# A change to a kernel

A Trainium2 kernel in raw Bass. Each change is traced through the code before it is run; then its result is given, and at the end why.

## The inputs

The reference program's inputs, by name, type and shape:

~~~text
x: float32 [8, 512, 256]
cond_1024: float32 [8, 256]
L0_cond_router_W: float32 [512, 8]
L0_cond_router_bias: float32 [8]
L0_cond_w1: float32 [256, 512]
L0_cond_w3: float32 [256, 512]
L0_cond_w2: float32 [512, 256]
L0_cond_W1e: float32 [8, 256, 256]
L0_cond_W2e: float32 [8, 256, 256]
L1_cond_Wxz: float32 [256, 256]
L1_cond_bxz: float32 [256]
L1_cond_Whz: float32 [256, 256]
L1_cond_bhz: float32 [256]
L1_cond_Wxr: float32 [256, 256]
L1_cond_bxr: float32 [256]
L1_cond_Whr: float32 [256, 256]
L1_cond_bhr: float32 [256]
L1_cond_Wxh: float32 [256, 256]
L1_cond_bxh: float32 [256]
L1_cond_Whh: float32 [256, 256]
L1_cond_bhh: float32 [256]
L1_cond_Whq: float32 [256, 256]
L1_cond_bhq: float32 [256]
~~~

## The kernel

This version passes the check below.

~~~python
import concourse.bass as bass
from concourse import mybir
from contextlib import ExitStack
def moe_then_gru(nc, x, cond, router_w, router_b, w1, w3, w2, we1, we2,
                 wxz, bxz, whz, bhz, wxr, bxr, whr, bhr, wxh, bxh, whh, bhh, whq, bhq, out):
    F32 = mybir.dt.float32
    ALU = mybir.AluOpType
    ACT = mybir.ActivationFunctionType
    AX = mybir.AxisListType
    B, T, C = x.shape
    P = 128
    TS = P // B
    NT = T // TS
    KC = C // P
    HS = w1.shape[1]
    NE = we1.shape[0]
    HE = we1.shape[2]
    NSH = HS // P
    NUP = NSH + NE
    NDN = 1 + NE
    NG = 4
    GW = C // NG
    Q = 32
    NI = GW // Q
    GATES = 3
    RW = GATES * GW
    TOP_K = 2
    HALF = TS // 2
    ctx = ExitStack()
    with ctx:
        def sb(name, shape):
            return ctx.enter_context(nc.sbuf_tensor(name, shape, F32))
        def sem(name):
            return ctx.enter_context(nc.semaphore(name))
        x_all = sb("x_all", [P, NT, C])
        xT_all = sb("xT_all", [P, NT, KC, P])
        cond_tok = sb("cond_tok", [P, C])
        condT = sb("condT", [P, KC, P])
        rw_sb = sb("rw_sb", [P, 2 * KC, NE])
        rbias = sb("rbias", [P, NE])
        w1_sb = sb("w1_sb", [P, KC, HS])
        w3_sb = sb("w3_sb", [P, KC, HS])
        w2_sb = sb("w2_sb", [P, NSH, C])
        we1_sb = sb("we1_sb", [P, NE, KC, HE])
        we2_sb = sb("we2_sb", [P, NE, HE // P, C])
        raw = [sb(f"raw{i}", [P, KC, C]) for i in range(7)]
        ordered = {r: sb(f"ordered{r}", [P, KC, C]) for r in (1, 3, 5, 6)}
        wxT = sb("wxT", [P, KC, NG, GATES, GW])
        whT = sb("whT", [P, GATES, NI, C])
        wqT = sb("wqT", [P, NI, C])
        bias_x = sb("bias_x", [P, NG, GATES, GW])
        bias_h = sb("bias_h", [P, NG, GATES, GW])
        bias_q = sb("bias_q", [P, C])
        ident = sb("ident", [P, P])
        zeros = sb("zeros", [P, RW])
        rank = sb("rank", [P, NE])
        logits = sb("logits", [P, NT, NE])
        rbase = sb("rbase", [P, NE])
        score = sb("score", [P, NT, NE])
        sel = sb("sel", [P, NT, NE])
        hit = sb("hit", [P, NT, NE])
        first = sb("first", [P, NT, NE])
        mask = sb("mask", [P, NT, NE])
        gates_all = sb("gates_all", [P, NT, NE])
        best = sb("best", [P, NT])
        den = sb("den", [P, NT])
        rden = sb("rden", [P, NT])
        okay = sb("okay", [P, NT])
        xT_cur = sb("xT_cur", [P, KC, P])
        x_cur = sb("x_cur", [P, C])
        gates_cur = sb("gates_cur", [P, NE])
        sig = sb("sig", [P, 2, P])
        silu = sb("silu", [P, 2, P])
        hid = sb("hid", [P, NUP, 2 * P])
        acc = sb("acc", [P, C])
        x1_cur = sb("x1_cur", [P, C])
        x1T = sb("x1T", [P, KC, P])
        xproj = sb("xproj", [P, NG, RW])
        xs = sb("xs", [P, TS, RW])
        state = sb("state", [P, 2, NI, Q])
        h0_rows = sb("h0_rows", [P, NI, Q])
        t_r = sb("t_r", [P, NI, Q])
        t_z = sb("t_z", [P, NI, Q])
        t_h = sb("t_h", [P, NI, Q])
        rh = sb("rh", [P, NI, Q])
        rhT = sb("rhT", [P, NI, Q])
        zs = sb("zs", [P, NI, Q])
        cand = sb("cand", [P, NI, Q])
        hist = sb("hist", [P, TS, NI, Q])
        yst = sb("yst", [P, NI, P])
        x_res = sb("x_res", [P, C])
        y_bias = sb("y_bias", [P, C])
        y_out = sb("y_out", [P, C])
        bank = [ctx.enter_context(nc.psum_tensor(f"bank{i}", [P, 512], F32)) for i in range(8)]
        r_ps, zc_ps = bank[0], bank[1]
        up_ps = bank[2:4]
        dn_ps = bank[4:6]
        xp_ps = bank[6]
        misc = bank[7]
        tr_ps = bank[2:6]
        by_token = nc.dram_tensor("gate_inputs_by_token", [P, NG, RW], F32, kind="Internal").ap()
        ld_x = sem("ld_x")
        ld_router = sem("ld_router")
        ld_gru = sem("ld_gru")
        ld_bias = sem("ld_bias")
        ld_w13 = sem("ld_w13")
        ld_w2 = sem("ld_w2")
        ld_we1 = sem("ld_we1")
        ld_we2 = sem("ld_we2")
        ident0 = sem("ident0")
        ident_ready = sem("ident_ready")
        consts_ready = sem("consts_ready")
        ordered_done = sem("ordered_done")
        tr_done = sem("tr_done")
        tr_act = sem("tr_act")
        tr_dve = sem("tr_dve")
        logits_done = sem("logits_done")
        logits_ready = sem("logits_ready")
        score_ready = sem("score_ready")
        gates_ready = sem("gates_ready")
        dve_setup = sem("dve_setup")
        bias_ready = sem("bias_ready")
        xT_loaded = sem("xT_loaded")
        xg_loaded = sem("xg_loaded")
        up_done = sem("up_done")
        sig_done = sem("sig_done")
        silu_done = sem("silu_done")
        shared_ready = sem("shared_ready")
        gelu_ready = sem("gelu_ready")
        dn_done = sem("dn_done")
        acc_done = sem("acc_done")
        x1_done = sem("x1_done")
        x1_stored = sem("x1_stored")
        x1T_done = sem("x1T_done")
        x1T_ready = sem("x1T_ready")
        xp_done = sem("xp_done")
        xp_ready = sem("xp_ready")
        xp_stored = sem("xp_stored")
        xs_first = sem("xs_first")
        xs_second = sem("xs_second")
        bits_set = sem("bits_set")
        seeded_r = sem("seeded_r")
        seeded_zc = sem("seeded_zc")
        hT_ready = sem("hT_ready")
        r_done = sem("r_done")
        z_done = sem("z_done")
        c_done = sem("c_done")
        tr_ready = sem("tr_ready")
        tz_ready = sem("tz_ready")
        th_ready = sem("th_ready")
        rh_done = sem("rh_done")
        rhT_ready = sem("rhT_ready")
        cand_done = sem("cand_done")
        state_done = sem("state_done")
        yst_ready = sem("yst_ready")
        y_done = sem("y_done")
        x_res_loaded = sem("x_res_loaded")
        y_bias_done = sem("y_bias_done")
        y_ready = sem("y_ready")
        out_stored = sem("out_stored")
        XG = NT * KC // 4
        WORDER = [(0, "x", 0), (2, "x", 1), (4, "x", 2), (1, "h", 0), (3, "h", 1), (5, "h", 2), (6, "q", 0)]
        WSCALE = {"x": [1.0, 1.0, 1.0], "h": [0.5, 0.5, 0.25], "q": [0.5]}
        WGROUPS = [(r, kind, gate, k) for r, kind, gate in WORDER for k in range(KC)]
        NTR = XG + 1 + len(WGROUPS)
        gru_w = [wxr, whr, wxz, whz, wxh, whh, whq]
        gate_bx = [bxr, bxz, bxh]
        gate_bh = [bhr, bhz, bhh]
        LDX, LDR, LDG = 16 * B, 16 * (2 + B), 16 * (7 + NG)
        LDB = 16 * (2 * GATES * 1 + 1)
        def evacuate(m):
            src = tr_ps[m % 4]
            if m < XG:
                n = 4 // KC
                return xT_all[:, m * n:(m + 1) * n, :, :].rearrange("p n k t -> p (n k t)"), src[:, 0:512], 1.0
            if m == XG:
                return condT[:, :, :].rearrange("p k t -> p (k t)"), src[:, 0:C], 1.0
            _, kind, gate, k = WGROUPS[m - XG - 1]
            s = WSCALE[kind][gate]
            if kind == "x":
                return wxT[:, k, :, gate, :], src[:, 0:C].rearrange("p (j n) -> p j n", j=NG), s
            if kind == "h":
                return whT[:, gate, k, :], src[:, 0:C], s
            return wqT[:, k, :], src[:, 0:C], s
        XP_STEP = 2
        Y_STEP = XP_STEP + KC * GATES
        DN_GAP1 = {10: [(0, 0)], 11: [(1, 0)], 12: [(2, 0)], 13: [(3, 1)], 14: [(5, 0)], 15: [(6, 1)]}
        DN_GAP2 = {6: [("shared", 0)], 7: [("shared", 1)], 8: [("shared", 2)], 9: [("shared", 3)],
                   10: [(0, 1)], 11: [(1, 1)], 12: [(2, 1), (3, 0)], 13: [(4, 0), (4, 1)],
                   14: [(5, 1), (6, 0)], 15: [(7, 0), (7, 1)]}
        ADD_GAP1 = {10: 0, 11: 1, 12: 2, 13: 3, 14: 5, 15: 6}
        ADD_GAP2 = {13: 4, 15: 7}
        def stages(n):
            return 0 <= n < NT, n + 2 < NT, 0 <= n + 1 < NT, 0 <= n - 1 < NT
        def iterations(eng, body):
            for n in (-2, -1, 0, 1):
                body(n, *stages(n), n + 3 < NT)
            with eng.Fori(2, NT - 3) as i:
                body(i, True, True, True, True, True)
            for n in range(NT - 3, NT + 1):
                body(n, *stages(n), n + 3 < NT)
        def above(n, least):
            return n >= least if isinstance(n, int) else True
        block = ctx.enter_context(nc.Block())
        @block.sync
        def _(sp):
            for b in range(B):
                sp.dma_start(x_all[b * TS:(b + 1) * TS, :, :],
                             x[b, :, :].rearrange("(n t) c -> t n c", t=TS)).then_inc(ld_x, 16)
            sp.dma_start(rw_sb[:, :, :], router_w.rearrange("(k p) e -> p k e", p=P)).then_inc(ld_router, 16)
            sp.dma_start(rbias[:, :], router_b.rearrange("(a e) -> a e", a=1).to_broadcast([P, NE])).then_inc(ld_router, 16)
            for b in range(B):
                sp.dma_start(cond_tok[b * TS:(b + 1) * TS, :],
                             cond[b:b + 1, :].to_broadcast([TS, C])).then_inc(ld_router, 16)
            for r in range(7):
                sp.dma_start(raw[r][:, :, :], gru_w[r].rearrange("(o p) c -> p o c", p=P)).then_inc(ld_gru, 16)
            sp.wait_ge(consts_ready, 1)
            for j in range(NG):
                sp.dma_start(h0_rows[Q * j:Q * j + B, :, :], cond[:, GW * j:GW * (j + 1)].rearrange("b (i q) -> b i q", i=NI)).then_inc(ld_gru, 16)
            sp.dma_start(w1_sb[:, :, :], w1.rearrange("(k p) h -> p k h", p=P)).then_inc(ld_w13, 16)
            sp.dma_start(w3_sb[:, :, :], w3.rearrange("(k p) h -> p k h", p=P)).then_inc(ld_w13, 16)
            sp.dma_start(we1_sb[:, :, :, :], we1.rearrange("e (k p) h -> p e k h", p=P)).then_inc(ld_we1, 16)
            sp.dma_start(w2_sb[:, :, :], w2.rearrange("(k p) c -> p k c", p=P)).then_inc(ld_w2, 16)
            sp.dma_start(we2_sb[:, :, :, :], we2.rearrange("e (k p) c -> p e k c", p=P)).then_inc(ld_we2, 16)
            for gate in range(GATES):
                for dst, src in ((bias_x, gate_bx[gate]), (bias_h, gate_bh[gate])):
                    sp.dma_start(dst[:, :, gate, :], src.rearrange("(a j n) -> a j n", a=1, j=NG)
                                 .to_broadcast([P, NG, GW])).then_inc(ld_bias, 16)
            sp.dma_start(bias_q[:, :], bhq.rearrange("(a c) -> a c", a=1).to_broadcast([P, C])).then_inc(ld_bias, 16)
            sp.wait_ge(tr_act, 1)
            sp.dma_start(xT_cur[:, :, :], xT_all[:, 0, :, :]).then_inc(xT_loaded, 16)
            def gate_rows(half, done):
                for j in range(NG):
                    src = by_token[:, j, :].rearrange("(b t) c -> b t c", b=B)[:, half * HALF:(half + 1) * HALF, :]
                    sp.dma_start(xs[Q * j:Q * j + B, half * HALF:(half + 1) * HALF, :], src).then_inc(done, 16)
            def body(n, scan, moe, proj, outs, more):
                if moe:
                    if above(n, -1):
                        sp.wait_ge(x1_done, n + 2)
                    sp.wait_ge(gates_ready, 1)
                    sp.dma_start(x_cur[:, :], x_all[:, bass.ds(n + 2, 1), :].rearrange("p a c -> p (a c)")).then_inc(xg_loaded, 16)
                    sp.dma_start(gates_cur[:, :], gates_all[:, bass.ds(n + 2, 1), :].rearrange("p a c -> p (a c)")).then_inc(xg_loaded, 16)
                if proj:
                    sp.wait_ge(x1_done, n + 2)
                    sp.dma_start(x_all[:, bass.ds(n + 1, 1), :].rearrange("p a c -> p (a c)"), x1_cur[:, :]).then_inc(x1_stored, 16)
                if outs:
                    if above(n, 2):
                        sp.wait_ge(y_ready, n - 1)
                    if not proj:
                        sp.wait_ge(x1_stored, 16 * n)
                    sp.dma_start(x_res[:, :], x_all[:, bass.ds(n - 1, 1), :].rearrange("p a c -> p (a c)")).then_inc(x_res_loaded, 16)
                if proj:
                    sp.wait_ge(xp_ready, GATES * (n + 2))
                    sp.dma_start(by_token, xproj[:, :, :]).then_inc(xp_stored, 16)
                    sp.wait_ge(xp_stored, 16 * (n + 2))
                    gate_rows(0, xs_first)
                if outs:
                    sp.wait_ge(y_ready, n)
                    sp.dma_start(out_tile(n - 1), y_out[:, :]).then_inc(out_stored, 16)
                if more:
                    sp.wait_ge(up_done, NUP * (n + 3))
                    sp.dma_start(xT_cur[:, :, :], xT_all[:, bass.ds(n + 3, 1), :, :].rearrange("p a k t -> p (a k) t")).then_inc(xT_loaded, 16)
                if proj:
                    if scan:
                        sp.wait_ge(seeded_zc, TS * (n + 1))
                    gate_rows(1, xs_second)
            def out_tile(n):
                return out[:, bass.ds(n * TS, TS), :]
            iterations(sp, body)
            sp.wait_ge(out_stored, 16 * NT)
        @block.gpsimd
        def _(pool):
            pool.memset(h0_rows[:, :, :], 0.0).then_inc(ident0, 1)
            pool.memset(ident[:, :], 0.0).then_inc(ident0, 1)
            pool.wait_ge(ident0, 2)
            pool.affine_select(out=ident[:, :], in_=ident[:, :], compare_op=ALU.not_equal, fill=1.0, base=0,
                               pattern=[[-1, P]], channel_multiplier=1).then_inc(ident_ready, 1)
            for e in range(NE):
                pool.memset(rank[:, e:e + 1], float(NE - e)).then_inc(ident0, 1)
            pool.memset(zeros[:, :], 0.0).then_inc(ident0, 1)
            pool.memset(xs[:, :, :], 0.0).then_inc(ident0, 1)
            pool.wait_ge(ident0, 2 + NE + 2)
            pool.drain().then_inc(consts_ready, 1)
            pool.wait_ge(ld_gru, LDG)
            for r, w in ordered.items():
                for o in range(KC):
                    pool.tensor_copy(w[:, o, :].rearrange("p (i j c) -> p i j c", i=NI, j=NG),
                                     raw[r][:, o, :].rearrange("p (j i c) -> p i j c", j=NG, i=NI)).then_inc(ordered_done, 1)
        @block.scalar
        def _(act):
            for m in range(0, NTR, 2):
                act.wait_ge(tr_done, m + 1)
                dst, src, s = evacuate(m)
                act.activation(dst, src, ACT.Copy, scale=s).then_inc(tr_act, 1)
            act.wait_ge(logits_ready, 1)
            act.activation(score[:, :, :], logits[:, :, :], ACT.Sigmoid).then_inc(score_ready, 1)
            def consume_up(n, u):
                ps = up_ps[u % 2]
                act.wait_ge(up_done, NUP * (n + 2) + u + 1)
                if u < NSH:
                    act.activation(sig[:, u % 2, :], ps[:, 0:P], ACT.Tanh, scale=0.5).then_inc(sig_done, 1)
                else:
                    act.activation(hid[:, u, :], ps[:, 0:2 * P], ACT.Gelu).then_inc(gelu_ready, 1)
            def seed(n, s, ps, cols, used, done):
                if s == 0:
                    act.wait_ge(xs_first, 16 * NG * (n + 1))
                if s == HALF:
                    act.wait_ge(xs_second, 16 * NG * (n + 1))
                if isinstance(n, int) and n == 0 and s == 0:
                    act.wait_ge(bits_set, 2)
                    act.wait_ge(consts_ready, 1)
                else:
                    act.wait_ge(used, TS * n + s)
                act.activation(ps[:, 0:cols.stop - cols.start], xs[:, s, cols], ACT.Copy).then_inc(done, 1)
            def seed_r(n, s):
                seed(n, s, r_ps, slice(0, GW), tr_ready, seeded_r)
            def seed_zc(n, s):
                seed(n, s, zc_ps, slice(GW, RW), th_ready, seeded_zc)
            def body(n, scan, moe, proj, outs, more):
                for s in range(TS):
                    after = (n, s + 1) if s + 1 < TS and scan else (n + 1, 0) if s + 1 == TS and proj else None
                    if scan:
                        act.wait_ge(r_done, TS * n + s + 1)
                        act.activation(t_r[:, :, :].rearrange("p i q -> p (i q)"), r_ps[:, 0:GW], ACT.Tanh, scale=0.5).then_inc(tr_ready, 1)
                    if after:
                        seed_r(*after)
                    if scan:
                        act.wait_ge(z_done, TS * n + s + 1)
                        act.activation(t_z[:, :, :].rearrange("p i q -> p (i q)"), zc_ps[:, 0:GW], ACT.Tanh, scale=0.5).then_inc(tz_ready, 1)
                    if outs and s == 0:
                        act.wait_ge(hT_ready, NI * (TS * n + 1))
                        if above(n, 2):
                            act.wait_ge(y_done, n - 1)
                        act.activation(yst[:, :, :].rearrange("p i (b t) -> p i b t", b=B),
                                       hist[:, :, :, 0:B].rearrange("p t i b -> p i b t"), ACT.Copy).then_inc(yst_ready, 1)
                    if moe and 1 <= s <= NUP:
                        consume_up(n, s - 1)
                    if scan:
                        act.wait_ge(c_done, TS * n + s + 1)
                        act.activation(t_h[:, :, :].rearrange("p i q -> p (i q)"), zc_ps[:, GW:2 * GW], ACT.Tanh).then_inc(th_ready, 1)
                    if after:
                        seed_zc(*after)
                    if proj and s == XP_STEP - 1:
                        act.wait_ge(x1T_done, n + 2)
                        act.activation(x1T[:, :, :].rearrange("p k t -> p (k t)"), misc[:, 0:C], ACT.Copy)\
                           .then_inc(x1T_ready, 1)
            iterations(act, body)
        @block.vector
        def _(dve):
            chain = [0]
            def link(ins):
                chain[0] += 1
                ins.then_inc(dve_setup, 1)
                dve.wait_ge(dve_setup, chain[0])
            for m in range(1, NTR, 2):
                dve.wait_ge(tr_done, m + 1)
                dst, src, s = evacuate(m)
                dve.tensor_scalar(dst, src, s, None, ALU.mult).then_inc(tr_dve, 1)
            dve.wait_ge(ld_router, LDR)
            dve.wait_ge(consts_ready, 1)
            dve.wait_ge(logits_done, 1)
            over_tiles = lambda a: a.rearrange("p (a e) -> p a e", a=1).to_broadcast([P, NT, NE])
            over_experts = lambda a: a.rearrange("p (n a) -> p n a", a=1).to_broadcast([P, NT, NE])
            link(dve.tensor_copy(rbase[:, :], misc[:, NT * NE:(NT + 1) * NE]))
            dve.tensor_tensor(logits[:, :, :], misc[:, 0:NT * NE].rearrange("p (n e) -> p n e", e=NE),
                              over_tiles(rbase[:, :]), ALU.add).then_inc(logits_ready, 1)
            dve.wait_ge(score_ready, 1)
            link(dve.tensor_tensor(sel[:, :, :], score[:, :, :], over_tiles(rbias[:, :]), ALU.add))
            for k in range(TOP_K):
                link(dve.tensor_reduce(best[:, :], sel[:, :, :], AX.X, ALU.max))
                link(dve.tensor_tensor(hit[:, :, :], sel[:, :, :], over_experts(best[:, :]), ALU.is_equal))
                link(dve.tensor_tensor(hit[:, :, :], hit[:, :, :], over_tiles(rank[:, :]), ALU.mult))
                link(dve.tensor_reduce(best[:, :], hit[:, :, :], AX.X, ALU.max))
                link(dve.tensor_tensor(first[:, :, :], hit[:, :, :], over_experts(best[:, :]), ALU.is_equal))
                if k == 0:
                    link(dve.tensor_copy(mask[:, :, :], first[:, :, :]))
                    link(dve.scalar_tensor_tensor(sel[:, :, :], first[:, :, :], -1e30, sel[:, :, :], ALU.mult, ALU.add))
                else:
                    link(dve.tensor_tensor(mask[:, :, :], mask[:, :, :], first[:, :, :], ALU.add))
            link(dve.tensor_tensor(score[:, :, :], score[:, :, :], mask[:, :, :], ALU.mult))
            link(dve.tensor_reduce(den[:, :], score[:, :, :], AX.X, ALU.add))
            link(dve.tensor_scalar(okay[:, :], den[:, :], 1e-9, None, ALU.is_gt))
            link(dve.tensor_scalar(rden[:, :], den[:, :], 1e-9, None, ALU.add))
            link(dve.reciprocal(rden[:, :], rden[:, :]))
            link(dve.tensor_tensor(rden[:, :], rden[:, :], okay[:, :], ALU.mult))
            link(dve.tensor_scalar(okay[:, :], okay[:, :], -1.0 / TOP_K, 1.0 / TOP_K, ALU.mult, ALU.add))
            link(dve.tensor_tensor(score[:, :, :], score[:, :, :], over_experts(rden[:, :]), ALU.mult))
            link(dve.tensor_tensor(mask[:, :, :], mask[:, :, :], over_experts(okay[:, :]), ALU.mult))
            dve.tensor_tensor(gates_all[:, :, :], score[:, :, :], mask[:, :, :], ALU.add).then_inc(gates_ready, 1)
            dve.wait_ge(ld_bias, LDB)
            dve.tensor_tensor(bias_x[:, :, :, :], bias_x[:, :, :, :], bias_h[:, :, :, :], ALU.add).then_inc(bias_ready, 1)
            dve.wait_ge(ld_gru, LDG)
            for i in range(NI):
                dve.tensor_scalar(state[:, 0, i, :], h0_rows[:, i, :], 2.0, None, ALU.mult).then_inc(state_done, 1)
            for i in range(NI):
                dve.wait_ge(state_done, i + 1)
                dve.transpose(hist[:, TS - 1, i, :], state[:, 0, i, :]).then_inc(hT_ready, 1)
            def shared_hidden(n, u):
                ps = up_ps[u % 2]
                dve.wait_ge(sig_done, NSH * (n + 2) + u + 1)
                dve.scalar_tensor_tensor(silu[:, u % 2, :], sig[:, u % 2, :], 1.0, ps[:, 0:P], ALU.add, ALU.mult)\
                   .then_inc(silu_done, 1)
                dve.wait_ge(silu_done, NSH * (n + 2) + u + 1)
                dve.tensor_tensor(hid[:, u, 0:P], silu[:, u % 2, :], ps[:, P:2 * P], ALU.mult).then_inc(shared_ready, 1)
            def accumulate(n, g):
                ps = dn_ps[g % 2]
                dve.wait_ge(dn_done, NDN * (n + 2) + g + 1)
                if g == 0:
                    if above(n, -1):
                        dve.wait_ge(x1_done, n + 2)
                    dve.tensor_scalar(acc[:, :], ps[:, 0:C], 0.5, None, ALU.mult).then_inc(acc_done, 1)
                    return
                if g == 1:
                    dve.wait_ge(xg_loaded, 32 * (n + 3))
                dve.wait_ge(acc_done, NDN * (n + 2) + g)
                dve.scalar_tensor_tensor(acc[:, :], ps[:, 0:C], gates_cur[:, g - 1:g], acc[:, :],
                                         ALU.mult, ALU.add).then_inc(acc_done, 1)
            def finish_x1(n):
                dve.wait_ge(acc_done, NDN * (n + 2))
                if above(n, 0):
                    dve.wait_ge(x1T_done, n + 1)
                    dve.wait_ge(x1_stored, 16 * (n + 1))
                dve.scalar_tensor_tensor(x1_cur[:, :], acc[:, :], 1.0 / (1 + TOP_K), x_cur[:, :],
                                         ALU.mult, ALU.add).then_inc(x1_done, 1)
            def add_bias(n, q):
                dve.wait_ge(xp_done, GATES * (n + 1) + q + 1)
                if isinstance(n, int) and n == -1:
                    dve.wait_ge(bias_ready, 1)
                else:
                    dve.wait_ge(xp_stored, 16 * (n + 1))
                    dve.wait_ge(xs_second, 16 * NG * (n + 1))
                    if q == GATES - 1:
                        dve.wait_ge(seeded_zc, TS * n + HALF)
                cols = slice(q * C, (q + 1) * C)
                dve.tensor_tensor(xproj[:, :, :].rearrange("p j c -> p (j c)")[:, cols],
                                  xp_ps[:, 0:C],
                                  bias_x[:, :, :, :].rearrange("p j g c -> p (j g c)")[:, cols],
                                  ALU.add).then_inc(xp_ready, 1)
            def finish_out(n):
                dve.wait_ge(y_done, n)
                if above(n, 2):
                    dve.wait_ge(y_ready, n - 1)
                dve.tensor_tensor(y_bias[:, :], misc[:, C:2 * C], bias_q[:, :], ALU.add).then_inc(y_bias_done, 1)
                dve.wait_ge(y_bias_done, n)
                dve.wait_ge(x_res_loaded, 16 * n)
                if above(n, 2):
                    dve.wait_ge(out_stored, 16 * (n - 1))
                dve.tensor_tensor(y_out[:, :], y_bias[:, :], x_res[:, :], ALU.add).then_inc(y_ready, 1)
            def body(n, scan, moe, proj, outs, more):
                for s in range(TS):
                    old, new = state[:, s % 2, :, :], state[:, (s + 1) % 2, :, :]
                    g = NI * (TS * n + s)
                    if scan:
                        dve.wait_ge(tr_ready, TS * n + s + 1)
                        for i in range(NI):
                            dve.scalar_tensor_tensor(rh[:, i, :], t_r[:, i, :], 1.0, old[:, i, :], ALU.add, ALU.mult)\
                               .then_inc(rh_done, 1)
                        for i in range(NI):
                            dve.wait_ge(rh_done, g + i + 1)
                            dve.transpose(rhT[:, i, :], rh[:, i, :]).then_inc(rhT_ready, 1)
                        dve.wait_ge(tz_ready, TS * n + s + 1)
                        dve.scalar_tensor_tensor(zs[:, :, :], t_z[:, :, :], 1.0, old, ALU.add, ALU.mult)
                    if s == 0 and proj:
                        accumulate(n - 1, NDN - 1)
                        finish_x1(n)
                    if moe and s in ADD_GAP1:
                        accumulate(n, ADD_GAP1[s])
                    if scan:
                        dve.wait_ge(th_ready, TS * n + s + 1)
                        for i in range(NI):
                            dve.scalar_tensor_tensor(cand[:, i, :], t_z[:, i, :], -1.0, t_h[:, i, :], ALU.add, ALU.mult)\
                               .then_inc(cand_done, 1)
                        for i in range(NI):
                            dve.wait_ge(cand_done, g + i + 1)
                            dve.scalar_tensor_tensor(new[:, i, :], zs[:, i, :], 0.5, cand[:, i, :], ALU.mult, ALU.subtract)\
                               .then_inc(state_done, 1)
                        for i in range(NI):
                            dve.wait_ge(state_done, g + NI + i + 1)
                            if s == 0 and i == 0 and outs:
                                dve.wait_ge(yst_ready, n)
                            dve.transpose(hist[:, s, i, :], new[:, i, :]).then_inc(hT_ready, 1)
                    if moe and 1 <= s <= NSH:
                        shared_hidden(n, s - 1)
                    if proj and s >= XP_STEP and (s - XP_STEP) % 2 == 1 and s < Y_STEP:
                        add_bias(n, (s - XP_STEP) // 2)
                    if outs and s == Y_STEP + NI - 1:
                        finish_out(n)
                    if moe and s in ADD_GAP2:
                        accumulate(n, ADD_GAP2[s])
            iterations(dve, body)
        @block.tensor
        def _(pe):
            pe.wait_ge(ident_ready, 1)
            pe.wait_ge(consts_ready, 1)
            for p in (r_ps, zc_ps):
                pe.matmul(p[:, 0:2 * GW], zeros[:, 0:P], zeros[:, 0:2 * GW], start=True, stop=True).then_inc(bits_set, 1)
            def transposes(m):
                if m >= 4:
                    pe.wait_ge(tr_act if m % 2 == 0 else tr_dve, (m - 4) // 2 + 1)
                dst = tr_ps[m % 4]
                if m < XG:
                    blocks = [x_all[:, (4 * m + i) // KC, ((4 * m + i) % KC) * P:((4 * m + i) % KC + 1) * P] for i in range(4)]
                elif m == XG:
                    blocks = [cond_tok[:, k * P:(k + 1) * P] for k in range(KC)]
                else:
                    r, kind, gate, k = WGROUPS[m - XG - 1]
                    blocks = [(raw[r] if kind == "x" else ordered[r])[:, o, k * P:(k + 1) * P] for o in range(KC)]
                for i, blk in enumerate(blocks):
                    last = pe.transpose(dst[:, i * P:(i + 1) * P], blk, ident[:, :])
                last.then_inc(tr_done, 1)
            pe.wait_ge(ld_x, LDX)
            for m in range(XG):
                transposes(m)
            pe.wait_ge(ld_router, LDR)
            transposes(XG)
            pe.wait_ge(ld_gru, LDG)
            pe.wait_ge(ordered_done, len(ordered) * KC)
            for m in range(XG + 1, NTR):
                transposes(m)
            pe.wait_ge(tr_act, XG // 2 + 1)
            pe.wait_ge(tr_dve, XG // 2)
            for k in range(KC):
                pe.matmul(misc[:, NT * NE:(NT + 1) * NE], condT[:, k, :], rw_sb[:, KC + k, :], start=(k == 0), stop=(k == KC - 1))
            for n in range(NT):
                for k in range(KC):
                    last = pe.matmul(misc[:, n * NE:(n + 1) * NE], xT_all[:, n, k, :], rw_sb[:, k, :],
                                     start=(k == 0), stop=(k == KC - 1))
            last.then_inc(logits_done, 1)
            pe.wait_ge(tr_act, (NTR + 1) // 2)
            pe.wait_ge(tr_dve, NTR // 2)
            def up(n, u, half):
                if half == 0:
                    if u == 0:
                        pe.wait_ge(xT_loaded, 16 * (n + 3))
                    if u < 2:
                        if above(n, -1):
                            pe.wait_ge(gelu_ready, NE * (n + 2) + u - 1)
                    elif u - 2 < NSH:
                        pe.wait_ge(shared_ready, NSH * (n + 2) + u - 1)
                    else:
                        pe.wait_ge(gelu_ready, NE * (n + 2) + u - 1 - NSH)
                dst = up_ps[u % 2][:, half * P:(half + 1) * P]
                for k in range(KC):
                    if u < NSH:
                        w = (w1_sb, w3_sb)[half][:, k, u * P:(u + 1) * P]
                    else:
                        w = we1_sb[:, u - NSH, k, half * P:(half + 1) * P]
                    last = pe.matmul(dst, w, xT_cur[:, k, :], start=(k == 0), stop=(k == KC - 1))
                if half == 1:
                    last.then_inc(up_done, 1)
            def down_shared(n, u):
                if u == 0:
                    if above(n, -1):
                        pe.wait_ge(acc_done, NDN * (n + 2))
                pe.wait_ge(shared_ready, NSH * (n + 2) + u + 1)
                last = pe.matmul(dn_ps[0][:, 0:C], hid[:, u, 0:P], w2_sb[:, u, :], start=(u == 0), stop=(u == NSH - 1))
                if u == NSH - 1:
                    last.then_inc(dn_done, 1)
            def down(n, e, k):
                if k == 0:
                    pe.wait_ge(gelu_ready, NE * (n + 2) + e + 1)
                    if e > 0:
                        pe.wait_ge(acc_done, NDN * (n + 2) + e)
                last = pe.matmul(dn_ps[(1 + e) % 2][:, 0:C], hid[:, NSH + e, k * P:(k + 1) * P], we2_sb[:, e, k, :],
                                 start=(k == 0), stop=(k == HE // P - 1))
                if k == HE // P - 1:
                    last.then_inc(dn_done, 1)
            def transpose_x1(n):
                pe.wait_ge(x1_done, n + 2)
                if above(n, 2):
                    pe.wait_ge(y_bias_done, n - 1)
                elif above(n, 0):
                    pe.wait_ge(x1T_ready, n + 1)
                else:
                    pe.wait_ge(logits_ready, 1)
                for k in range(KC):
                    last = pe.transpose(misc[:, k * P:(k + 1) * P], x1_cur[:, k * P:(k + 1) * P], ident[:, :])
                last.then_inc(x1T_done, 1)
            def project(n, q, k):
                if k == 0:
                    if q == 0:
                        pe.wait_ge(x1T_ready, n + 2)
                    if q > 0 or above(n, 0):
                        pe.wait_ge(xp_ready, GATES * (n + 1) + q)
                last = pe.matmul(xp_ps[:, 0:C], x1T[:, k, :],
                                 wxT[:, k, :, :, :].rearrange("p j g c -> p (j g c)")[:, q * C:(q + 1) * C],
                                 start=(k == 0), stop=(k == KC - 1))
                if k == KC - 1:
                    last.then_inc(xp_done, 1)
            def output(n, i):
                if i == 0:
                    pe.wait_ge(yst_ready, n)
                    if above(n, 2):
                        pe.wait_ge(y_bias_done, n - 1)
                last = pe.matmul(misc[:, C:2 * C], yst[:, i, :], wqT[:, i, :], start=(i == 0), stop=(i == NI - 1))
                if i == NI - 1:
                    last.then_inc(y_done, 1)
            def gate_product(ps, col, gate, lhsT, i):
                for j in range(NG):
                    last = pe.matmul(ps[Q * j:Q * j + B, col:col + GW], lhsT[:, i, 0:B],
                                     whT[:, gate, i, j * GW:(j + 1) * GW], start=False, stop=(i == NI - 1),
                                     tile_position=(0, Q * j), skip_group_check=True)
                return last
            def body(n, scan, moe, proj, outs, more):
                for s in range(TS):
                    hT = hist[:, (s - 1) % TS, :, :]
                    g = NI * (TS * n + s)
                    if scan:
                        for i in range(NI):
                            pe.wait_ge(hT_ready, g + i + 1)
                            if i == 0:
                                pe.wait_ge(seeded_r, TS * n + s + 1)
                            last = gate_product(r_ps, 0, 0, hT, i)
                        last.then_inc(r_done, 1)
                        pe.wait_ge(seeded_zc, TS * n + s + 1)
                        for i in range(NI):
                            last = gate_product(zc_ps, 0, 1, hT, i)
                        last.then_inc(z_done, 1)
                    if proj and s == XP_STEP - 1:
                        transpose_x1(n)
                    if proj and XP_STEP <= s < Y_STEP:
                        project(n, (s - XP_STEP) // 2, (s - XP_STEP) % 2)
                    if outs and Y_STEP <= s < Y_STEP + NI:
                        output(n, s - Y_STEP)
                    if moe:
                        for e, k in DN_GAP1.get(s, []):
                            down(n, e, k)
                    if scan:
                        for i in range(NI):
                            pe.wait_ge(rhT_ready, g + i + 1)
                            if i == 0:
                                pe.wait_ge(tz_ready, TS * n + s + 1)
                            last = gate_product(zc_ps, GW, 2, rhT, i)
                        last.then_inc(c_done, 1)
                    if moe:
                        if s < NUP:
                            up(n, s, 0)
                            up(n, s, 1)
                        for e, k in DN_GAP2.get(s, []):
                            down_shared(n, k) if e == "shared" else down(n, e, k)
            pe.wait_ge(ld_w13, 32)
            pe.wait_ge(ld_we1, 16)
            pe.wait_ge(ld_w2, 16)
            pe.wait_ge(ld_we2, 16)
            iterations(pe, body)
_INS = ['x', 'cond_1024', 'L0_cond_router_W', 'L0_cond_router_bias', 'L0_cond_w1', 'L0_cond_w3', 'L0_cond_w2',
        'L0_cond_W1e', 'L0_cond_W2e', 'L1_cond_Wxz', 'L1_cond_bxz', 'L1_cond_Whz', 'L1_cond_bhz', 'L1_cond_Wxr',
        'L1_cond_bxr', 'L1_cond_Whr', 'L1_cond_bhr', 'L1_cond_Wxh', 'L1_cond_bxh', 'L1_cond_Whh', 'L1_cond_bhh',
        'L1_cond_Whq', 'L1_cond_bhq']
def kernel(**inputs):
    import numpy as np
    import concourse.bacc as bacc
    from concourse.bass_utils import run_bass_kernel_spmd
    nc = bacc.Bacc("TRN2", target_bir_lowering=False, num_devices=1)
    arrays, args = {}, []
    for name in _INS:
        a = np.ascontiguousarray(inputs[name])
        arrays[f"in_{name}"] = a
        args.append(nc.dram_tensor(f"in_{name}", a.shape, mybir.dt.from_np(a.dtype), kind="ExternalInput").ap())
    args.append(nc.dram_tensor("out_0", arrays["in_x"].shape, mybir.dt.float32, kind="ExternalOutput").ap())
    moe_then_gru(nc, *args)
    r = run_bass_kernel_spmd(nc, [arrays], core_ids=[0])
    return r.results[0]["out_0"]
~~~

## The check

Each version is built for the chip and then run in the instruction-level simulator with its race detector on. The run must end, and the outputs must be finite and agree with the reference within bounds. A version can fail by a data race, a semaphore race, a deadlock, NaN or inf, wrong values, a read of memory that it has not written, or a refusal by the build. The simulator fills memory that was never written with NaN and refuses most reads of bytes that still belong to an earlier tile.

## Change 1, to the kernel above

~~~diff
--- before.py
+++ after.py
@@ -52,7 +52,7 @@
         bias_h = sb("bias_h", [P, NG, GATES, GW])
         bias_q = sb("bias_q", [P, C])
         ident = sb("ident", [P, P])
-        zeros = sb("zeros", [P, RW])
+        zeros = sb("zeros", [P, P])
         rank = sb("rank", [P, NE])
         logits = sb("logits", [P, NT, NE])
         rbase = sb("rbase", [P, NE])
@@ -69,8 +69,7 @@
         xT_cur = sb("xT_cur", [P, KC, P])
         x_cur = sb("x_cur", [P, C])
         gates_cur = sb("gates_cur", [P, NE])
-        sig = sb("sig", [P, 2, P])
-        silu = sb("silu", [P, 2, P])
+        sig = sb("sig", [P, NSH, P])
         hid = sb("hid", [P, NUP, 2 * P])
         acc = sb("acc", [P, C])
         x1_cur = sb("x1_cur", [P, C])
@@ -93,9 +92,8 @@
         y_out = sb("y_out", [P, C])
         bank = [ctx.enter_context(nc.psum_tensor(f"bank{i}", [P, 512], F32)) for i in range(8)]
         r_ps, zc_ps = bank[0], bank[1]
-        up_ps = bank[2:4]
-        dn_ps = bank[4:6]
-        xp_ps = bank[6]
+        up_ps = bank[2:5]
+        dn_ps = bank[5:7]
         misc = bank[7]
         tr_ps = bank[2:6]
         by_token = nc.dram_tensor("gate_inputs_by_token", [P, NG, RW], F32, kind="Internal").ap()
@@ -184,12 +182,18 @@
             return wqT[:, k, :], src[:, 0:C], s
         XP_STEP = 2
         Y_STEP = XP_STEP + KC * GATES
-        DN_GAP1 = {10: [(0, 0)], 11: [(1, 0)], 12: [(2, 0)], 13: [(3, 1)], 14: [(5, 0)], 15: [(6, 1)]}
-        DN_GAP2 = {6: [("shared", 0)], 7: [("shared", 1)], 8: [("shared", 2)], 9: [("shared", 3)],
-                   10: [(0, 1)], 11: [(1, 1)], 12: [(2, 1), (3, 0)], 13: [(4, 0), (4, 1)],
-                   14: [(5, 1), (6, 0)], 15: [(7, 0), (7, 1)]}
-        ADD_GAP1 = {10: 0, 11: 1, 12: 2, 13: 3, 14: 5, 15: 6}
-        ADD_GAP2 = {13: 4, 15: 7}
+        UP_MM = 2 * KC
+        UP_GAP1 = {0: range(0, 2), 1: range(7, 9)}
+        UP_GAP2 = {0: range(2, 7), **{s: range(4 + 5 * s, min(9 + 5 * s, NUP * UP_MM)) for s in range(1, 9)}}
+        ACT_GAP1 = {1: [0], 2: [2], 3: [3], 4: [4, 5], 5: [6], 6: [7], 7: [8], 8: [9, 10], 9: [11]}
+        ACT_GAP2 = {1: [1]}
+        SILU_GAP1 = {1: 0, 2: 2, 3: 3}
+        SILU_GAP2 = {1: 1}
+        DN_GAP1 = {10: [("shared", 2)], 11: [(0, 1)], 12: [(2, 0)], 13: [(3, 1)], 14: [(5, 0)], 15: [(6, 1)]}
+        DN_GAP2 = {9: [("shared", 0), ("shared", 1)], 10: [("shared", 3), (0, 0)], 11: [(1, 0), (1, 1)],
+                   12: [(2, 1), (3, 0)], 13: [(4, 0), (4, 1)], 14: [(5, 1), (6, 0)], 15: [(7, 0), (7, 1)]}
+        ADD_GAP1 = {12: 2, 14: 5}
+        ADD_GAP2 = {10: 0, 11: 1, 12: 3, 13: 4, 14: 6, 15: 7}
         def stages(n):
             return 0 <= n < NT, n + 2 < NT, 0 <= n + 1 < NT, 0 <= n - 1 < NT
         def iterations(eng, body):
@@ -295,10 +299,10 @@
             act.wait_ge(logits_ready, 1)
             act.activation(score[:, :, :], logits[:, :, :], ACT.Sigmoid).then_inc(score_ready, 1)
             def consume_up(n, u):
-                ps = up_ps[u % 2]
+                ps = up_ps[u % len(up_ps)]
                 act.wait_ge(up_done, NUP * (n + 2) + u + 1)
                 if u < NSH:
-                    act.activation(sig[:, u % 2, :], ps[:, 0:P], ACT.Tanh, scale=0.5).then_inc(sig_done, 1)
+                    act.activation(sig[:, u, :], ps[:, 0:P], ACT.Tanh, scale=0.5).then_inc(sig_done, 1)
                 else:
                     act.activation(hid[:, u, :], ps[:, 0:2 * P], ACT.Gelu).then_inc(gelu_ready, 1)
             def seed(n, s, ps, cols, used, done):
@@ -333,13 +337,17 @@
                             act.wait_ge(y_done, n - 1)
                         act.activation(yst[:, :, :].rearrange("p i (b t) -> p i b t", b=B),
                                        hist[:, :, :, 0:B].rearrange("p t i b -> p i b t"), ACT.Copy).then_inc(yst_ready, 1)
-                    if moe and 1 <= s <= NUP:
-                        consume_up(n, s - 1)
+                    if moe:
+                        for u in ACT_GAP1.get(s, []):
+                            consume_up(n, u)
                     if scan:
                         act.wait_ge(c_done, TS * n + s + 1)
                         act.activation(t_h[:, :, :].rearrange("p i q -> p (i q)"), zc_ps[:, GW:2 * GW], ACT.Tanh).then_inc(th_ready, 1)
                     if after:
                         seed_zc(*after)
+                    if moe:
+                        for u in ACT_GAP2.get(s, []):
+                            consume_up(n, u)
                     if proj and s == XP_STEP - 1:
                         act.wait_ge(x1T_done, n + 2)
                         act.activation(x1T[:, :, :].rearrange("p k t -> p (k t)"), misc[:, 0:C], ACT.Copy)\
@@ -396,12 +404,12 @@
                 dve.wait_ge(state_done, i + 1)
                 dve.transpose(hist[:, TS - 1, i, :], state[:, 0, i, :]).then_inc(hT_ready, 1)
             def shared_hidden(n, u):
-                ps = up_ps[u % 2]
+                ps = up_ps[u % len(up_ps)]
                 dve.wait_ge(sig_done, NSH * (n + 2) + u + 1)
-                dve.scalar_tensor_tensor(silu[:, u % 2, :], sig[:, u % 2, :], 1.0, ps[:, 0:P], ALU.add, ALU.mult)\
+                dve.scalar_tensor_tensor(hid[:, u, P:2 * P], sig[:, u, :], 1.0, ps[:, 0:P], ALU.add, ALU.mult)\
                    .then_inc(silu_done, 1)
                 dve.wait_ge(silu_done, NSH * (n + 2) + u + 1)
-                dve.tensor_tensor(hid[:, u, 0:P], silu[:, u % 2, :], ps[:, P:2 * P], ALU.mult).then_inc(shared_ready, 1)
+                dve.tensor_tensor(hid[:, u, 0:P], hid[:, u, P:2 * P], ps[:, P:2 * P], ALU.mult).then_inc(shared_ready, 1)
             def accumulate(n, g):
                 ps = dn_ps[g % 2]
                 dve.wait_ge(dn_done, NDN * (n + 2) + g + 1)
@@ -433,14 +441,14 @@
                         dve.wait_ge(seeded_zc, TS * n + HALF)
                 cols = slice(q * C, (q + 1) * C)
                 dve.tensor_tensor(xproj[:, :, :].rearrange("p j c -> p (j c)")[:, cols],
-                                  xp_ps[:, 0:C],
+                                  misc[:, 0:C],
                                   bias_x[:, :, :, :].rearrange("p j g c -> p (j g c)")[:, cols],
                                   ALU.add).then_inc(xp_ready, 1)
             def finish_out(n):
                 dve.wait_ge(y_done, n)
                 if above(n, 2):
                     dve.wait_ge(y_ready, n - 1)
-                dve.tensor_tensor(y_bias[:, :], misc[:, C:2 * C], bias_q[:, :], ALU.add).then_inc(y_bias_done, 1)
+                dve.tensor_tensor(y_bias[:, :], misc[:, 0:C], bias_q[:, :], ALU.add).then_inc(y_bias_done, 1)
                 dve.wait_ge(y_bias_done, n)
                 dve.wait_ge(x_res_loaded, 16 * n)
                 if above(n, 2):
@@ -463,6 +471,8 @@
                     if s == 0 and proj:
                         accumulate(n - 1, NDN - 1)
                         finish_x1(n)
+                    if moe and s in SILU_GAP1:
+                        shared_hidden(n, SILU_GAP1[s])
                     if moe and s in ADD_GAP1:
                         accumulate(n, ADD_GAP1[s])
                     if scan:
@@ -479,8 +489,8 @@
                             if s == 0 and i == 0 and outs:
                                 dve.wait_ge(yst_ready, n)
                             dve.transpose(hist[:, s, i, :], new[:, i, :]).then_inc(hT_ready, 1)
-                    if moe and 1 <= s <= NSH:
-                        shared_hidden(n, s - 1)
+                    if moe and s in SILU_GAP2:
+                        shared_hidden(n, SILU_GAP2[s])
                     if proj and s >= XP_STEP and (s - XP_STEP) % 2 == 1 and s < Y_STEP:
                         add_bias(n, (s - XP_STEP) // 2)
                     if outs and s == Y_STEP + NI - 1:
@@ -493,7 +503,7 @@
             pe.wait_ge(ident_ready, 1)
             pe.wait_ge(consts_ready, 1)
             for p in (r_ps, zc_ps):
-                pe.matmul(p[:, 0:2 * GW], zeros[:, 0:P], zeros[:, 0:2 * GW], start=True, stop=True).then_inc(bits_set, 1)
+                pe.matmul(p[:, 0:2 * GW], zeros[:, :], zeros[:, 0:2 * GW], start=True, stop=True).then_inc(bits_set, 1)
             def transposes(m):
                 if m >= 4:
                     pe.wait_ge(tr_act if m % 2 == 0 else tr_dve, (m - 4) // 2 + 1)
@@ -528,25 +538,26 @@
             last.then_inc(logits_done, 1)
             pe.wait_ge(tr_act, (NTR + 1) // 2)
             pe.wait_ge(tr_dve, NTR // 2)
-            def up(n, u, half):
-                if half == 0:
+            def up(n, m):
+                u, half, k = m // UP_MM, m % UP_MM // KC, m % KC
+                ring = len(up_ps)
+                if m % UP_MM == 0:
                     if u == 0:
                         pe.wait_ge(xT_loaded, 16 * (n + 3))
-                    if u < 2:
+                    if u < ring:
                         if above(n, -1):
-                            pe.wait_ge(gelu_ready, NE * (n + 2) + u - 1)
-                    elif u - 2 < NSH:
-                        pe.wait_ge(shared_ready, NSH * (n + 2) + u - 1)
+                            pe.wait_ge(gelu_ready, NE * (n + 2) + u + 1 - ring)
+                    elif u - ring < NSH:
+                        pe.wait_ge(shared_ready, NSH * (n + 2) + u + 1 - ring)
                     else:
-                        pe.wait_ge(gelu_ready, NE * (n + 2) + u - 1 - NSH)
-                dst = up_ps[u % 2][:, half * P:(half + 1) * P]
-                for k in range(KC):
-                    if u < NSH:
-                        w = (w1_sb, w3_sb)[half][:, k, u * P:(u + 1) * P]
-                    else:
-                        w = we1_sb[:, u - NSH, k, half * P:(half + 1) * P]
-                    last = pe.matmul(dst, w, xT_cur[:, k, :], start=(k == 0), stop=(k == KC - 1))
-                if half == 1:
+                        pe.wait_ge(gelu_ready, NE * (n + 2) + u + 1 - ring - NSH)
+                if u < NSH:
+                    w = (w1_sb, w3_sb)[half][:, k, u * P:(u + 1) * P]
+                else:
+                    w = we1_sb[:, u - NSH, k, half * P:(half + 1) * P]
+                last = pe.matmul(up_ps[u % ring][:, half * P:(half + 1) * P], w, xT_cur[:, k, :],
+                                 start=(k == 0), stop=(k == KC - 1))
+                if m % UP_MM == UP_MM - 1:
                     last.then_inc(up_done, 1)
             def down_shared(n, u):
                 if u == 0:
@@ -582,7 +593,7 @@
                         pe.wait_ge(x1T_ready, n + 2)
                     if q > 0 or above(n, 0):
                         pe.wait_ge(xp_ready, GATES * (n + 1) + q)
-                last = pe.matmul(xp_ps[:, 0:C], x1T[:, k, :],
+                last = pe.matmul(misc[:, 0:C], x1T[:, k, :],
                                  wxT[:, k, :, :, :].rearrange("p j g c -> p (j g c)")[:, q * C:(q + 1) * C],
                                  start=(k == 0), stop=(k == KC - 1))
                 if k == KC - 1:
@@ -592,7 +603,7 @@
                     pe.wait_ge(yst_ready, n)
                     if above(n, 2):
                         pe.wait_ge(y_bias_done, n - 1)
-                last = pe.matmul(misc[:, C:2 * C], yst[:, i, :], wqT[:, i, :], start=(i == 0), stop=(i == NI - 1))
+                last = pe.matmul(misc[:, 0:C], yst[:, i, :], wqT[:, i, :], start=(i == 0), stop=(i == NI - 1))
                 if i == NI - 1:
                     last.then_inc(y_done, 1)
             def gate_product(ps, col, gate, lhsT, i):
@@ -623,8 +634,10 @@
                     if outs and Y_STEP <= s < Y_STEP + NI:
                         output(n, s - Y_STEP)
                     if moe:
+                        for m in UP_GAP1.get(s, []):
+                            up(n, m)
                         for e, k in DN_GAP1.get(s, []):
-                            down(n, e, k)
+                            down_shared(n, k) if e == "shared" else down(n, e, k)
                     if scan:
                         for i in range(NI):
                             pe.wait_ge(rhT_ready, g + i + 1)
@@ -633,9 +646,8 @@
                             last = gate_product(zc_ps, GW, 2, rhT, i)
                         last.then_inc(c_done, 1)
                     if moe:
-                        if s < NUP:
-                            up(n, s, 0)
-                            up(n, s, 1)
+                        for m in UP_GAP2.get(s, []):
+                            up(n, m)
                         for e, k in DN_GAP2.get(s, []):
                             down_shared(n, k) if e == "shared" else down(n, e, k)
             pe.wait_ge(ld_w13, 32)
~~~

### Trace

1. Inventory, in diff order.
 - `zeros` shrinks from `[P, RW]` to `[P, P]`.
 - `sig` grows to `[P, NSH, P]`, and `silu` is removed.
 - `up_ps` becomes banks 2-4 and `dn_ps` banks 5-6. `xp_ps` is removed, so bank 6 passes to `dn_ps`.
 - New step tables `UP_*`, `ACT_*`, `SILU_*`, `DN_*`, `ADD_*` replace the old ones.
 - `consume_up` and its ACT call sites use a ring of 3.
 - `shared_hidden` keeps its intermediate in `hid[:, u, P:2*P]`.
 - `add_bias` reads `misc[:, 0:C]`, and `finish_out` reads `misc[:, 0:C]` instead of `misc[:, C:2*C]`.
 - DVE gets shared-hidden calls in two gaps.
 - The PE seed matmul uses `zeros[:, :]`. `up` becomes one matmul per index `m`.
 - `project` and `output` write `misc[:, 0:C]`. The PE gap calls are altered.

2. Sizes. The tables fix `NSH = 4` and `NE = 8`, so `NUP = 12`. `Y_STEP = XP_STEP + KC * GATES`, with the old `misc[:, C:2*C]` inside 512 columns and steps up to 15, fits C = 256, KC = 2, TS = 16, B = 8, GW = 64, NI = 2, RW = 192. Is `zeros[:, 0:2 * GW]` still in bounds? It covers 128 columns of a 128-column tensor, so yes. Nothing else reads `zeros`.

3. SBUF. Loss: `zeros` 256 B and `silu` 1024 B per partition. Gain: `sig` 1024 B. The total falls.

4. `up` ring, `UP_MM = 4`. Step 0 issues m = 0..6, step 1 m = 7..13, then five per step up to m = 47 at step 8. No index is skipped or repeated.
 - u = 3 (m = 12, step 1 GAP2) waits `shared_ready` 4(n+2)+1. That is `shared_hidden(0)` at DVE step 1 GAP1, fed by ACT GAP1 u = 0, whose `up_done` came at step 0. Every link sits before PE's wait, and no cycle forms.
 - u = 4 (m = 16, step 2) waits for 2, given by `SILU_GAP2` at step 1 after ACT's u = 1.
 - u = 7 (m = 28, step 4) waits `gelu_ready` 8(n+2)+1, given by ACT u = 4 at step 4, whose matmuls ended at m = 19 in step 3.
 - u = 11 (m = 44, step 8) waits for 5, given by ACT u = 8 at step 7, whose matmuls ended at m = 35 in step 6.
 - Wraparound: u = 0 of the next tile waits 8(n+2)-2, which covers u = 9, the last user of ring slot 0. u = 1 and u = 2 wait for u = 10 and u = 11. The ring closes.

5. `hid[:, u, P:2*P]` for u < 4: is it read before its write, or shared with another user? `silu_done` separates the write from the read, and `down_shared` reads only `hid[:, u, 0:P]`. Gelu writes only u ≥ 4. The `sig` slot is rewritten a tile later, after `up_done`, which follows PE's earlier `shared_ready` waits. Each DVE instruction there has one PSUM input, as the Trainium skill's PSUM page requires.

6. Down products. Group g uses `dn_ps[g % 2]`.
 - Shared products run at steps 9 and 10. Group 0 is added in DVE GAP2 of step 10.
 - `down(n, 1, 0)` at step 11 GAP2 waits `acc_done` 9(n+2)+1, already issued at step 10.
 - `(3, 0)` at step 12 GAP2 waits for 9(n+2)+3, given by g = 2 in DVE GAP1 of step 12. Its product finished at step 11 GAP2.
 - `(6, 0)` at step 14 waits for g = 5 in GAP1 of step 14, whose product ended at step 13. `(7, 0)` at step 15 waits for g = 6, in GAP2 of step 14.
 - g = 8 is added at step 0 of the next body. No cycle is found, and bank 6 now has only this user after setup.

7. `misc[:, 0:C]` now has three users per body: `transpose_x1` (step 1), `project` (steps 2-7) and `output` (steps 8-9). Does each writer wait for the previous reader?
 - Transpose to project: `project` with q = 0 waits `x1T_ready` n+2, which ACT raises after copying misc out. Closed.
 - project q to q+1: `pe.wait_ge(xp_ready, GATES * (n + 1) + q)`. Closed for q = 1 and 2.
 - Output to the next transpose: `y_bias_done` n-1 for n ≥ 2. Closed for the preceding `finish_out`.
 - Last add_bias to the next transpose when no output lies between (n = 0, 1): the transpose waits `x1_done` n+2, raised by DVE's `finish_x1`, which is later in DVE's in-order queue.

8. Project q = 2 to `output(n, 0)`, in a middle body n = 2. At step 7 PE issues `project(n, 2, 1)`, raising `xp_done` to 12. DVE calls `add_bias(n, 2)` at the end of its step 7. It waits `xp_done` 12, reads `misc[:, 0:C]`, and raises `xp_ready` to 12. At step 8 PE calls `output(n, 0)`, whose only waits are `yst_ready` n and, for n ≥ 2, `y_bias_done` n-1. The latter was reached by the preceding tile's `finish_out`. The first matmul has `start=True` and overwrites columns 0..255.

9. Could another PE wait between these points imply that the read is over?
 - Step 7 after the project: `rhT_ready`, `tz_ready`, and `gelu_ready` for m = 40. The DVE one, `rhT_ready`, was raised earlier in DVE's step 7 than `add_bias`.
 - Step 8: `hT_ready` up to 2*(16n+8)+2, raised by the `hist` transposes of DVE step 7, which stand in program order before `add_bias`.
 - `seeded_r` and `seeded_zc` for step 8 come from ACT. ACT waits there on `r_done`, `z_done`, `xs_second`, `tr_ready`, `th_ready`, `c_done` and `up_done`. None of those DMA, PE or ACT events follows the DVE read.
 - The step 8 `rhT_ready` wait, which would follow `add_bias` in DVE order, is placed after the `output` call.
 The first PE wait on `xp_ready` 12 is in `project(n + 1, 0, 0)`, one body too late.

10. Was that gap covered earlier? Previously the read was of bank 6 and the write of bank 7, so no wait was needed. Now a DVE read and a TensorE write use the same bytes of one bank with nothing ordering them. The Trainium skill's PSUM page says the hardware neither arbitrates nor stalls such a pair but raises a collision. The window is tight: both start once DVE's last `hist` transpose has finished, PE running 16 small gate products while DVE runs `add_bias`. Timing may keep the values right, but it gives no ordering. The first body with both `proj` and `outs` is n = 1, where even the `y_bias_done` wait is absent.

11. `output` to `finish_out` is ordered by `y_done`. `finish_out` runs at step 9 and its reader precedes the next transpose as in step 7.

12. Forecast. Shapes, SBUF space, the rings and the deadlock paths come out clean. The one fault is the write-after-read on `misc[:, 0:C]` between `add_bias(n, 2)` and `output(n, 0)`, from n = 1 on. It holds on every schedule as an absent ordering, so the race detector should report it before any wrong value matters.

Verdict before the run: it fails with a data race (chance of passing: 6 in 100).

### Result

The version failed with a data race.

~~~text
PsumBankConflict: PSUM bank conflict (core 0): PE WRITE(bank7) and the earlier DVE READ(bank7) both use PSUM bank 7, partitions 0-31, and nothing orders them: the earlier instruction is DVE instruction #381 and engine PE is only synchronized with DVE instructions through #380.
Prior Instruction I-2369 : DVE TensorTensor wait:S[seeded_zc]>=24 out=[dt.float32@xproj_set+512:[[768, 128], [1, 256]]] in=[dt.float32@bank7_set:[[512, 128], [1, 256]], dt.float32@bias_x_set+512:[[768, 128], [1, 256]]] op=AluOpType.add  update:S[xp_ready]++1
Current Instruction I-5646 :  PE Matmult wait:S[yst_ready]>=1 out=[dt.float32@bank7_set:[[512, 128], [1, 256]]] in=[dt.float32@wqT_set:[[512, 128], [1, 256]], dt.float32@yst_set:[[256, 128], [1, 128]]] start_tensor_calc=True stop_tensor_calc=False tile_size=(128, 128) tile_position=(0, 0) 
~~~

## Trying a fix

Step 8 already found this fault. DVE #381, reading bank7 and raising `xp_ready`, is `add_bias(n, 2)`; the PE Matmult waiting `yst_ready` >= 1 is `output(1, 0)`, synchronized only through #380. The repair must make `output` wait for that third `xp_ready` increment.

~~~diff
--- before.py
+++ after.py
@@ -632,4 +632,6 @@
                     if proj and XP_STEP <= s < Y_STEP:
                         project(n, (s - XP_STEP) // 2, (s - XP_STEP) % 2)
+                    if outs and proj and s == Y_STEP:
+                        pe.wait_ge(xp_ready, GATES * (n + 2))
                     if outs and Y_STEP <= s < Y_STEP + NI:
                         output(n, s - Y_STEP)
~~~

The wait counts `add_bias(n, 2)`, so `output(n, 0)` follows its read. PE raised the needed `xp_done` at step 7, and `seeded_zc` at `TS * n + HALF` comes from ACT step 6, so no cycle forms. The `proj` condition avoids an unreachable count in the last bodies, where `y_bias_done` orders the reuse. The rings and down products recount clean; a race hidden behind the first remains the main risk. Chance of passing: 91 in 100.

The patched version passed the check.

The run confirms that the added wait orders the reported pair and that no further fault shows in the simulator; the patched version was not run on a chip. It cures the fault with one edge per body that has both stages. It gives up the overlap of the first `output` matmul with `add_bias(n, 2)`. The `y_bias_done` wait in `output` adds no ordering in those bodies, and did not before the patch: `transpose_x1(n)`, earlier in PE's queue, already waits for the same count.

## Why change 1 failed

Two engines that use the same PSUM bank and quadrant need an ordering between them, a read followed by a write included. The message applies this rule, and the Trainium skill's PSUM page agrees, since hardware does not arbitrate. Before the change the read was of `xp_ps` and the write went to `misc`, two separate banks, so no wait was needed. A run on a chip could end with a collision error and wrong data whenever the two overlap (not run).

The trace in hindsight. Steps 8 to 10 decided the case and hold: the exact pair, the missing wait, and n = 1 as the first body. One count in step 4 is off, since step 8 issues four `up` matmuls (m = 44..47), not five. A detail in step 10 is off too: of the 16 gate products, the four with i = 0 for the r gate wait only for the first `hist` transpose, so not all 16 start after the last one. The missing ordering does not depend on it. Step 7's closing of the transpose for n = 0 and 1 through `x1_done` also stands: the patched version keeps those waits and passed. The ring and deadlock closings of steps 4 and 6 are likewise upheld in the simulator by the patched version, which keeps those lines.

To carry over. When a change puts results from two PSUM banks into one, check that each writer is ordered after the last access that another engine makes to the previous result, by its own wait, by an earlier wait on its engine or through a third engine, in every body including the first. A wait met by an instruction that stands before that access, as the `hist` transposes stand before `add_bias` here, does not cover it.
